# A change to a kernel

A Trainium2 kernel in raw Bass. Each change is traced through the code before it is run; then its result is given, and at the end why.

## The inputs

From the reference program:

~~~python
kernel_name = 'mk_adj_preln_d4_adj_r2_7baa1c'
~~~

The reference program's inputs, by name, type and shape:

~~~text
x: float32 [128, 64, 384]
adj: float32 [128, 64, 64]
L0_gnn_W_left: float32 [2, 384, 384]
L0_gnn_W_right: float32 [2, 384, 384]
L0_gnn_W_lin: float32 [2, 384, 384]
L0_gnn_b_lin: float32 [2, 384]
L0_gnn_ln_a: float32 [2, 384]
L0_gnn_ln_b: float32 [2, 384]
L1_gnn_Wq: float32 [384, 384]
L1_gnn_bq: float32 [384]
L1_gnn_Wk: float32 [384, 384]
L1_gnn_bk: float32 [384]
L1_gnn_Wv: float32 [384, 384]
L1_gnn_bv: float32 [384]
L1_gnn_beta: float32 []
L2_gnn_Wl: float32 [2, 384, 384]
L2_gnn_bl: float32 [2, 384]
L2_gnn_Ws: float32 [2, 384, 384]
L2_gnn_bs: float32 [2, 384]
L2_gnn_Wr: float32 [2, 384, 384]
L2_gnn_br: float32 [2, 384]
L2_gnn_ln_w: float32 [2, 384]
L2_gnn_ln_b: float32 [2, 384]
L3_gnn_Wq: float32 [384, 384]
L3_gnn_Wk: float32 [384, 384]
L3_gnn_Wv: float32 [384, 384]
L3_gnn_bv: float32 [384]
L3_gnn_Wo: float32 [384, 384]
L3_gnn_bo: float32 [384]
~~~

## The kernel

This version passes the check below. Parts that the changes do not touch are left out, as marked.

~~~python
import itertools
from contextlib import ExitStack
import numpy as np
import concourse.bass as bass
from concourse import mybir
F32 = mybir.dt.float32
F32R = mybir.dt.float32r
ALU = mybir.AluOpType
ACT = mybir.ActivationFunctionType
AX = mybir.AxisListType
P = 128
S = 64
H = 384
C = H // P
B = 128
T = 4
GT = T * P
# ... lines 18 to 32 left out
K_ID, K_SIDE, K_TRI = range(3)
PHASES = [
    dict(kind="gnn", mats=(0, 1, 2), wT=2, wN=1, rows=(V_L0B0,), cols=(), norm=None, first=True, second=False),
    dict(kind="gnn", mats=(3, 4, 5), wT=2, wN=1, rows=(V_L0B1, V_L0A1, V_L0N1), cols=(V_L0A0, V_L0N0), norm=True,
         first=False, second=True),
    dict(kind="att1", mats=(7, 6, 8), wT=2, wN=1, rows=(V_BV,), cols=(V_BK, V_BQ), norm=None, first=False,
         second=False),
    dict(kind="gcn", mats=(9, 10, 11), wT=0, wN=3, rows=(V_BL0, V_BS0, V_BR0), cols=(), norm=None, first=True,
         second=False),
    dict(kind="gcn", mats=(12, 13, 14), wT=0, wN=3, rows=(V_BL1, V_BS1, V_BR1, V_G1, V_N1), cols=(V_G0, V_N0),
         norm=True, first=False, second=True),
    dict(kind="att3", mats=(16, 15, 17, 18), wT=2, wN=1, rows=(V_BV3, V_BO3), cols=(), norm=None, first=False,
# ... lines 45 to 47 left out
class Group:
    def __init__(self, turn, p):
        self.turn, self.p = turn, p
    def __add__(self, d):
        return Group(self.turn, self.p + d)
    @property
    def par(self):
        return self.p % 2
    @property
    def index(self):
        return self.turn * 2 + self.p
    @property
    def slot(self):
        return ((self.turn + self.p // 2) % 2) * 2 + self.p % 2
class Steps:
    def __init__(self, sem):
        self.sem, self.per, self.base = sem, 4, LEAD
    def at(self, g, k):
        return g.turn * (2 * self.per) + (g.p * self.per + k + 1 + self.base)
    def next_phase(self):
        self.base += NG * self.per
# ... lines 69 to 77 left out
def graph_layers(nc, x_in, adj, adj_t, w_all, v_all, v_cols, beta, masks, x_mid, z_mid, out):
    x_view = [t.rearrange("(g t p) f -> g p t f", p=P, t=T) for t in (x_in, x_mid, z_mid, out)]
    adjc_view = adj.rearrange("(g t a) q k -> g (a q) t k", t=T, a=2)
    adjt_view = adj_t.rearrange("(g t a) k q -> g (a k) t q", t=T, a=2)
    w_view = w_all.rearrange("m (c p) o -> m p c o", p=P)
    with ExitStack() as ctx:
        def sb(name, shape, dt=F32):
            return ctx.enter_context(nc.sbuf_tensor(name, shape, dt))
        def sem(name):
# ... lines 87 to 93 stand in the diff
        halfs = sb("halfs", [P, 2, T])
        x_ring = sb("x_ring", [P, 4, T, H])
        z_sb = sb("z_sb", [P, T, H])
        def f32r(first, *shape):
# ... lines 98 to 108 stand in the diff
        biasm = sb("biasm", [P, T, S])
        stats = sb("stats", [P, T, 6])
        mv = sb("mv", [P, T, 2])
        ve = sb("ve", [P, T])
        rstd = sb("rstd", [P, T])
        negb = sb("negb", [P, T])
        v_x = sb("v_x", [P, T, 2, PAIRS, 2 * HD + 2])
        ROOM = 17280
        room = sb("room", [P, ROOM])
        psum = ctx.enter_context(nc.psum_tensor("psum", [P, 8, 512], F32))
        pp = [psum[:, b, :] for b in (0, 1)]
        s_bank, tp, ob = psum[:, 2:6, 0:C * S], psum[:, 6, 0:H], psum[:, 7, :]
        at = [0]
        def take(*shape):
            n = int(np.prod(shape))
            view = room[:, at[0]:at[0] + n]
            at[0] += n
            assert at[0] <= ROOM, at[0]
            names = "abcde"[:len(shape)]
            if len(shape) == 1:
                return view
            return view.rearrange(f"p ({' '.join(names)}) -> p {' '.join(names)}",
                                  **dict(zip(names, shape)))
        q_T = take(2, C, GT)
        k_T = take(2, C, GT)
        s_sb = take(2, HEADS, S)
        p_T = take(PAIRS, P)
        o_n = take(2, H)
        mx = take(2, HEADS)
        am = take(2, HEADS)
        sums = take(2, HEADS)
        rinv = take(2, HEADS)
        at[0] = 0
        h_full = take(2, C, GT)
        n_T = take(C, T, 2, 2, S)
        lin = take(2, T, H + 1)
        sides = take(T, 2, S)
        v_sb = take(T, 2, S)
        ut, et = take(T, S), take(T, S)
        d_x = take(T, P)
        y4 = take(T, H)
        bstat4, bmv4 = take(T, 6), take(T, 2)
# ... lines 151 to 157 stand in the diff
        bstat4c, bmv4c = take(T, 6), take(T, 2)
        nmax4 = take(T)
# ... lines 160 to 166 stand in the diff
        boot, mask_in, par_in = sem("boot"), sem("mask_in"), sem("par_in")
        col_in, w_in, w_split = sem("col_in"), sem("w_in"), sem("w_split")
        v_set = sem("v_set")
        blocks_set = sem("blocks_set")
        init_done = sem("init_done")
        A = {n: s.at for n, s in st.items()}
        def done(ins, name):
            return ins.then_inc(st[name].sem, 1)
        def after(eng, name, g, k):
            eng.wait_ge(st[name].sem, A[name](g, k))
        def settle(eng):
            eng.sem_inc(settled, 1)
        def n_parts(ph):
            return ph["wT"] * C + ph["wN"] * T
        def set_per(ph):
# ... lines 182 to 188 stand in the diff
            used += "" if ph["norm"] else "bn ag ve rstd nb z "
# ... lines 190 to 196 stand in the diff
            ld["z_in"].used = bool(ph["norm"])
            ld["adj_in2"].used = kind == "gnn"
            st["pp"].per = n_parts(ph)
            st["evac_n"].per = ph["wN"] * T
            if ph["wT"]:
# ... lines 202 to 207 stand in the diff
            for s in (*st.values(), *ld.values()):
                s.next_phase()
        def reset():
            for s in st.values():
                s.base = LEAD
            for s in ld.values():
                s.base = 1
        def phases():
            reset()
            for n, ph in enumerate(PHASES):
# ... lines 218 to 220 left out
        def enter(eng, n):
            if n and not PHASES[n]["second"]:
                result = st[result_of(PHASES[n - 1])]
                eng.wait_ge(result.sem, result.base)
        def result_of(ph):
            return "z1" if ph["first"] else "xr"
# ... lines 227 to 234 left out
        T_SLOT, N_SLOT, H_SLOT = (0, 1, 2, 3, 4, 5), (6, 10, 11, 12), (7, 8, 9)
# ... lines 236 to 241 left out
        G_SLOT, GH_SLOT = (0, 1, 2, 3, 4, 5, 6, 7, 11, 12, 13, 14), (8, 9, 10)
# ... lines 243 to 248 left out
        def _(sp):
            sp.wait_ge(boot, 1)
            sp.dma_start(x_ring[:, 0], x_view[0][0]).then_inc(ld["x_in"].sem(Group(0, 0)), 16)
            sp.dma_start(mask[:], masks.rearrange("m p f -> p m f")).then_inc(mask_in, 16)
            sp.dma_start(beta_sb[:], beta.to_broadcast([P, 1])).then_inc(mask_in, 16)
            for n, ph in phases():
# ... lines 255 to 258 left out
                def load_x(src, g, index):
                    sp.wait_ge(ld["stored"].sem(g), ld["stored"].at(g + -4))
                    sp.dma_start(x_ring[:, bass.ds(g.slot, 1)].rearrange("p a t f -> p (a t) f"),
                                 src[bass.ds(index, 1)].rearrange("a p t f -> p (a t) f")).then_inc(
                                     ld["x_in"].sem(g), 16)
                def load_z(g, index):
                    after(sp, "th", g + -1, C - 1)
                    sp.dma_start(z_sb[:], zs[bass.ds(index, 1)].rearrange("a p t f -> p (a t) f")).then_inc(
                        ld["z_in"].sem(g), 16)
                def load_adj(ph, g, index):
                    sp.dma_start(adjc[:, g.par], adjc_view[bass.ds(index, 1)].rearrange(
                        "a p t k -> p (a t) k")).then_inc(ld["adj_in"].sem(g), 16)
                    if ph["kind"] == "gnn":
# ... lines 272 to 288 left out
                for i, r in enumerate(ph["rows"]):
                    sp.dma_start(rows[:, i], v_all[r:r + 1, :].to_broadcast([P, H])).then_inc(par_in, 16)
# ... lines 291 to 301 left out
                def body(g, one, two):
# ... lines 303 to 305 left out
                    dst = zs if ph["first"] else xd
# ... lines 307 to 335 left out
        def _(pool):
# ... lines 337 to 344 left out
            for n, ph in phases():
                kind = ph["kind"]
# ... lines 347 to 363 left out
                if kind == "gnn":
                    if ph["first"]:
                        nc.gpsimd.memset(d_x[:], 0.0).then_inc(blocks_set, 1)
                        nc.gpsimd.memset(lin[:, :, :, H:H + 1], 1.0).then_inc(blocks_set, 1)
                        pool.wait_ge(blocks_set, 2)
                    def sides_of(g):
# ... lines 370 to 373 left out
                        side = mask[:, K_SIDE].rearrange("p (s k) -> p s k", k=S)
# ... lines 375 to 389 left out
                            done(nc.gpsimd.tensor_tensor(d_x[r, :, r], et[r], biasc[r, g.par], ALU.mult), "dT")
# ... lines 391 to 393 left out
                        done(nc.gpsimd.tensor_tensor(root4, bmv4[:, :, 1], halfs[:, 0], ALU.pow), "sq")
                    def affine(g, t):
                        after(pool, "z1", g, t)
                        done(nc.gpsimd.tensor_tensor(y4[:, t], y4[:, t], rows[:, 1], ALU.mult), "m1")
                        after(pool, "m1", g, t)
                        done(nc.gpsimd.tensor_tensor(y4[:, t], y4[:, t], rows[:, 2], ALU.add), "m2")
# ... lines 400 to 415 left out
                elif kind.startswith("att"):
                    def shift(g, t):
                        b = t % 2
                        after(pool, "mxr", g, t)
                        if kind == "att3":
                            after(pool, "absr", g, t)
                        done(nc.gpsimd.tensor_tensor(s_sb[:, b], s_sb[:, b],
                                                     mx[:, b].unsqueeze(2).to_broadcast([P, HEADS, S]),
                                                     ALU.subtract), "sub")
                    def weigh(g, t):
                        b = t % 2
                        if kind == "att3":
                            after(pool, "ri", g, t)
                            done(nc.gpsimd.tensor_tensor(s_sb[:, b], s_sb[:, b],
                                                         rinv[:, b].unsqueeze(2).to_broadcast([P, HEADS, S]),
                                                         ALU.mult), "n0")
                    def add_to_x(g, t):
# ... lines 433 to 436 left out
                        if kind == "att1":
                            after(pool, "o", g, t)
                            settle(pool)
                            done(nc.gpsimd.tensor_tensor(x_t, x_t, o_n[:, t % 2], ALU.add), "xr")
                        else:
                            settle(pool)
                            done(nc.gpsimd.tensor_tensor(x_t, x_t, rows[:, 1], ALU.add), "xb")
# ... lines 444 to 456 left out
                        if one:
                            weigh(g + 1, 0)
                            shift(g + 1, 1)
                        add_to_x(g, 3)
                    shift(Group(0, 0), 0)
                    shift(Group(0, 0), 1)
# ... lines 463 to 471 stand in the diff
                        after(pool, "tp", G + -1, 0)
                        after(pool, "sm", G + -1, 0)
                        done(nc.gpsimd.tensor_tensor(dm, es, adjc[:, G.par], ALU.mult), "dd")
                        after(pool, "dd", G, 0)
                        after(pool, "ri", G + -1, 0)
                        eye = mask[:, K_TRI, S:2 * S].unsqueeze(1).to_broadcast([P, T, S])
                        done(nc.gpsimd.tensor_tensor(dj, dm, eye, ALU.mult), "dg")
                    def sigma_of(g):
                        after(pool, "vv", g, 0)
                        after(pool, "nbb", g + -1, 0)
                        after(pool, "z1", g + -1, T - 1)
                        done(nc.gpsimd.tensor_tensor(scl4c, vv4, halfs[:, 1], ALU.pow), "sq")
                    def affine(g, t):
                        after(pool, "z1", g, t)
                        done(nc.gpsimd.tensor_tensor(y4c[:, t], y4c[:, t], rows[:, 3], ALU.mult), "m1")
                        after(pool, "m1", g, t)
                        done(nc.gpsimd.tensor_tensor(y4c[:, t], y4c[:, t], rows[:, 4], ALU.add), "m2")
# ... lines 489 to 503 left out
        def _(pe):
            pe.wait_ge(boot, 1)
            pe.wait_ge(mask_in, 32)
            ident = mask[:, K_ID]
            for n, ph in phases():
                kind = ph["kind"]
                nT, nP = ph["wT"] * C, n_parts(ph)
                if kind == "gnn":
                    def turn_next(g, first=False):
# ... lines 513 to 516 left out
                        for c in range(C):
                            if c == 2:
                                after(pe, "relu", g, 0)
                            elif first:
                                if n:
                                    after(pe, "evac_n", g, -1)
                            elif c == 0:
                                after(pe, "evac_t", g + -1, 2 * C - 1)
                            else:
                                after(pe, "evac_n", g + -1, 0)
                            for t in range(T):
                                mm = nc.tensor.transpose(bank_of(g + 1, H_SLOT[c])[:, t * P:(t + 1) * P],
                                                         z_sb[:, t, c * P:(c + 1) * P], ident)
                            done(mm, "th")
                    def part(G, j, first=False, turned=True):
                        if j == 0:
                            after(pe, "lo", G, C - 1)
# ... lines 534 to 548 left out
                        dst = bank_of(G, slot_of(j))
                        k = 0
                        for c in range(C):
                            for wpart, hpart in ((w_hi, h_hi2), (w_hi, h_lo2), (w_lo, h_hi2)):
                                if j < 2 * C:
                                    m, oc = divmod(j, C)
                                    mm = nc.tensor.matmul(dst, wpart[m][:, c, oc * P:(oc + 1) * P], hpart[G.par][:, c],
                                                          start=(k == 0), stop=(k == 3 * C - 1))
                                else:
                                    t = j - 2 * C
                                    mm = nc.tensor.matmul(dst[:, 0:H], hpart[G.par][:, c, t * P:(t + 1) * P],
# ... lines 560 to 562 left out
                    def score(G):
                        after(pe, "evac_t", G, 2 * C - 1)
                        after(pe, "mu", G + -1, 0)
                        for t in range(T):
                            for c in range(C):
                                for a in (0, 1):
                                    mm = nc.tensor.matmul(
# ... lines 570 to 573 left out
                    def mix(g, t):
                        if t == 0:
                            after(pe, "dT", g, 1)
                        after(pe, "evac_n", g, t)
                        after(pe, "z1", g + -1, t)
                        done(nc.tensor.matmul(psum[:, 4 + t, 0:H + 1], d_x[:, t], lin[:, g.par, t], start=True, stop=True),
                             "cx")
# ... lines 581 to 595 left out
                    if ph["first"]:
                        pe.wait_ge(blocks_set, 2)
# ... lines 598 to 606 left out
                if kind.startswith("att"):
                    third = kind == "att3"
                    part_slot, h_slot = (A3_SLOT, A3H_SLOT) if third else (A1_SLOT, A1H_SLOT)
                    def turn_next(g, c, first=False):
# ... lines 611 to 623 left out
                        dst = pp[c % 2] if first else bank_of(g + 1, h_slot[c])
                        for t in range(T):
                            mm = nc.tensor.transpose(dst[:, t * P:(t + 1) * P], z_sb[:, t, c * P:(c + 1) * P], ident)
                        done(mm, "th")
                    def part(G, j, first=False, turned=True):
# ... lines 629 to 666 left out
                        dst = bank_of(G, part_slot[j])
                        k = 0
                        for c in range(C):
                            for wpart, hpart in ((w_hi, h_hi2), (w_hi, h_lo2), (w_lo, h_hi2)):
                                if j < 2 * C:
                                    m, oc = divmod(j, C)
                                    mm = nc.tensor.matmul(dst, wpart[m][:, c, oc * P:(oc + 1) * P], hpart[G.par][:, c],
                                                          start=(k == 0), stop=(k == 3 * C - 1))
                                else:
                                    t = j - 2 * C
                                    mm = nc.tensor.matmul(dst[:, 0:H], hpart[G.par][:, c, t * P:(t + 1) * P],
# ... lines 678 to 680 left out
                    def score(g, t):
# ... lines 682 to 684 left out
                        for c in range(C):
                            for a in (0, 1):
                                own = slice(t * P + a * S, t * P + (a + 1) * S)
                                for j in range(HC):
                                    r = slice(j * HD, (j + 1) * HD)
                                    mm = nc.tensor.matmul(psum[a * S:(a + 1) * S, 2 + j, c * S:(c + 1) * S],
# ... lines 691 to 693 left out
                    def turn_p(g, t, half):
# ... lines 695 to 697 left out
                        for i in range(3):
                            u = 2 * (3 * half + i)
                            mm = nc.tensor.transpose(tp[:, i * P:(i + 1) * P],
                                                     s_sb[:, t % 2, u:u + 2].rearrange("p h k -> p (h k)"), ident)
                        done(mm, "tp")
                    def mix(g, t):
                        after(pe, "pt", g, 2 * t + 1)
                        after(pe, "evac_n", g, t)
                        after(pe, "olo" if third else "o", g, t - 1)
                        if third:
                            for c, a, v in itertools.product(range(C), (0, 1), (0, 1)):
                                w = 2 * c + v
                                mm = nc.tensor.matmul(
                                    ob[v * S:(v + 1) * S, c * P + a * S:c * P + (a + 1) * S],
                                    v_x[:, t, a, w, 0:2 * HD], p_T[:, w, a * S:(a + 1) * S],
                                    start=True, stop=True, skip_group_check=True)
                        else:
                            width = 2 * HD + 2
                            for w in range(PAIRS):
                                for a in (0, 1):
                                    own = slice(a * S, (a + 1) * S)
                                    mm = nc.tensor.matmul(ob[own, w * width:(w + 1) * width], p_T[:, w, own],
                                                          v_x[:, t, a, w], start=True, stop=True,
                                                          skip_group_check=True)
                        done(mm, "av")
                    def out(g, t, one, two):
# ... lines 724 to 734 left out
                        dst = bank_of(g + 1, Y_SLOT[t])
                        k = 0
                        for c in range(C):
                            for wpart, opart in ((w_hi, o_hi), (w_hi, o_lo), (w_lo, o_hi)):
                                mm = nc.tensor.matmul(dst[:, 0:H], opart[:, b, c * P:(c + 1) * P],
# ... lines 740 to 742 left out
                    def body(g, one, two):
# ... lines 744 to 765 left out
                        mix(g, 1)
# ... lines 767 to 775 left out
                        mix(g, 2)
# ... lines 777 to 782 left out
                        if third:
                            mix(g, 3)
                            project(9)
                        else:
                            project(9)
                            mix(g, 3)
# ... lines 789 to 808 left out
                else:
                    def turn_next(g, first=False):
# ... lines 811 to 814 left out
                        for c in range(C):
                            if c == 2:
                                after(pe, "relu", g, 0)
                            elif not first:
                                after(pe, "evac_n", g + -1, 6 + c)
                            elif n:
                                after(pe, "evac_n", g, -1)
                            for t in range(T):
                                mm = nc.tensor.transpose(bank_of(g + 1, GH_SLOT[c])[:, t * P:(t + 1) * P],
                                                         z_sb[:, t, c * P:(c + 1) * P], ident)
                            done(mm, "th")
# ... lines 826 to 831 stand in the diff
                            else:
                                after(pe, "evac_n", G + -1, 10 + j)
                        elif j < 8 or j >= 10:
                            after(pe, "evac_n", G, j - 2)
                        elif turned:
                            after(pe, "relu", G + 1, j - 7)
                        else:
                            after(pe, "evac_n", G, 15 - j)
# ... lines 840 to 848 stand in the diff
                    def score(G):
                        after(pe, "relu", G, C - 1)
                        after(pe, "ex", G + -1, T - 1)
                        for t in range(T):
                            for c in range(C):
                                for a in (0, 1):
                                    hh = h_full[:, G.par, c, t * P + a * S:t * P + (a + 1) * S]
                                    mm = nc.tensor.matmul(psum[a * S:(a + 1) * S, 2, t * S:(t + 1) * S], hh, hh,
                                                          start=(c == 0), stop=(c == C - 1))
# ... lines 858 to 882 stand in the diff
                            for j in range(2, 6):
                                part(g + 1, j)
                            turn_d(g + 1)
                            part(g + 1, 6)
                            part(g + 1, 7)
                            if two:
                                turn_next(g + 2)
                            for j in range(8, nP):
# ... lines 891 to 898 stand in the diff
                        part(Group(0, 0), j, first=True)
                    turn_d(Group(0, 0))
                    turn_next(Group(0, 1))
                    pe.wait_ge(w_split, 2 * w_total(n))
                    for j in range(8, nP):
                        part(Group(0, 0), j)
# ... lines 905 to 907 left out
        def _(act):
            act.wait_ge(boot, 1)
            for n, ph in phases():
                kind = ph["kind"]
                att = kind.startswith("att")
# ... lines 913 to 915 left out
                def normed(g, t):
                    if ph["norm"]:
                        return
                    if t == 0:
                        after(act, "nb", g, 0)
                        after(act, "th", g + -1, C - 1)
                    settle(act)
                    done(nc.scalar.activation(z_sb[:, t], x_ring[:, bass.ds(g.slot, 1), t].rearrange(
                        "p a f -> p (a f)"), ACT.Identity, bias=negb[:, t:t + 1], scale=rstd[:, t:t + 1]), "z")
                def activate(g, c):
                    after(act, "th", g, c)
                    dst = h_full[:, g.par, c]
                    src = bank_of(g + 1, (H_SLOT if kind == "gnn" else GH_SLOT)[c])
                    if ph["norm"]:
                        ins = nc.scalar.activation(dst, src, ACT.Relu, bias=cols[:, 1, c:c + 1],
                                                   scale=cols[:, 0, c:c + 1])
                    else:
                        ins = nc.scalar.activation(dst, src, ACT.Relu)
                    done(ins, "relu")
                if att:
                    third = kind == "att3"
                    def top_h(g, c, first=False):
                        after(act, "th", g, c)
                        src = pp[c % 2] if first else bank_of(g + 1, (A3H_SLOT if third else A1H_SLOT)[c])
                        done(nc.scalar.activation(h_hi2[g.par][:, c], src, ACT.Relu), "hi")
                    def keep_t(G, j):
                        after(act, "pp", G, j)
                        m, c = divmod(j, C)
                        dst = (k_T, q_T)[m][:, G.par, c]
                        src = bank_of(G, (A3_SLOT if third else A1_SLOT)[j])
                        if third:
                            ins = nc.scalar.activation(dst, src, ACT.Identity)
                        else:
                            ins = nc.scalar.activation(dst, src, ACT.Identity, bias=cols[:, m, c:c + 1])
# ... lines 950 to 953 left out
                    def keep_p(g, t, half):
                        after(act, "tp", g, 2 * t + half)
                        after(act, "av", g, t - 1)
                        done(nc.scalar.activation(p_T[:, 3 * half:3 * half + 3].rearrange("p i q -> p (i q)"), tp,
                                                  ACT.Identity), "pt")
# ... lines 959 to 1018 left out
                elif kind == "gnn":
                    def keep_n(G, j):
                        after(act, "pp", G, j)
                        side, c = divmod(j, C)
# ... lines 1023 to 1025 left out
                    def exps(G):
                        after(act, "t3", G, 0)
                        after(act, "dT", G + -1, 1)
                        done(nc.scalar.activation(et, ut, ACT.Exp, scale=1.0 / TEMPER), "ex")
                    def scaled(g, t):
                        after(act, "nbb", g, 0)
                        if ph["first"]:
                            dst = x_ring[:, bass.ds(g.slot, 1), t].rearrange("p a f -> p (a f)")
                            settle(act)
                        else:
                            after(act, "xr", g + -1, t)
                            dst = y4[:, t]
                        done(nc.scalar.activation(dst, psum[:, 4 + t, 0:H], ACT.Identity, bias=nscl4[:, t:t + 1],
                                                  scale=scl4[:, t:t + 1]), "z1")
# ... lines 1040 to 1076 left out
                else:
                    def exps(G, t):
                        if t == 0:
                            after(act, "um", G, 0)
                            after(act, "dd", G + -1, 0)
                            after(act, "rp", G + -2, 0)
                        done(nc.scalar.activation(es[:, t], psum[:, 2, t * S:(t + 1) * S], ACT.Exp, scale=1.0 / TEMPER,
                                                  bias=nms4[:, G.par, t:t + 1], accum_out=esum4[:, G.par, t:t + 1]), "ex")
                    def scaled(g, t):
                        after(act, "nbb", g, 0)
                        if ph["first"]:
                            dst = x_ring[:, bass.ds(g.slot, 1), t].rearrange("p a f -> p (a f)")
                            settle(act)
                        else:
                            after(act, "xr", g + -1, t)
# ... lines 1092 to 1099 stand in the diff
                            scaled(g, t)
                        if two:
                            for t in range(T):
                                normed(g + 2, t)
                            for c in range(C):
                                activate(g + 2, c)
                    for t in range(T):
                        normed(Group(0, 0), t)
                    enter(act, n)
                    for c in range(C):
# ... lines 1110 to 1115 stand in the diff
                        activate(Group(0, 1), c)
                    sweep(act, body)
                    continue
        @block.vector
        def _(dve):
            dve.wait_ge(boot, 1)
            dve.wait_ge(mask_in, 32)
            for n, ph in phases():
                kind = ph["kind"]
                att = kind.startswith("att")
                def stats_of(g, *halves):
                    if ph["norm"]:
                        return
                    for half in halves:
                        if half == 0:
                            dve.wait_ge(ld["x_in"].sem(g), ld["x_in"].at(g))
                            after(dve, "ag", g, -1)
                            settle(dve)
                        for t in (2 * half, 2 * half + 1):
                            done(nc.vector.bn_stats(stats[:, t], x_ring[:, bass.ds(g.slot, 1), t].rearrange(
                                "p a f -> p (a f)")), "bn")
                        if half == 1:
                            after(dve, "bn", g, T - 1)
                            after(dve, "nb", g, -1)
                            settle(dve)
# ... lines 1141 to 1145 left out
                def shift_of(g):
# ... lines 1147 to 1150 left out
                    done(nc.vector.scalar_tensor_tensor(out=negb[:], in0=mv[:, :, 0], scalar=-1.0, in1=rstd[:],
                                                        op0=ALU.mult, op1=ALU.mult), "nb")
                def split(g, c):
                    src = h_full[:, g.par, c]
                    after(dve, "relu", g, c)
                    hi, lo = h_hi2[g.par], h_lo2[g.par]
                    done(nc.vector.tensor_copy(hi[:, c], src), "hi")
                    after(dve, "hi", g, c)
                    done(nc.vector.tensor_tensor(lo[:, c], src, hi[:, c].bitcast(F32), ALU.subtract), "lo")
                def keep_nat(g, i):
                    m, t = divmod(i, T)
                    if kind == "gnn":
                        after(dve, "pp", g, 2 * C + i)
                        src = bank_of(g, slot_of(2 * C + i))[:, 0:H]
                        dst = lin[:, g.par, t, 0:H]
                    else:
                        after(dve, "pp", g, i)
                        src = bank_of(g, G_SLOT[i])[:, 0:H]
                        dst = lin3[:, g.par, m, t]
                    done(nc.vector.tensor_tensor(dst, src, rows[:, m], ALU.add), "evac_n")
                def split_w(n, m):
                    k = w_total(n - 1) + m + 1
                    dve.wait_ge(w_in, 16 * k)
                    nc.vector.tensor_copy(w_hi[m][:], w_raw[:]).then_inc(w_split, 1)
                    dve.wait_ge(w_split, 2 * k - 1)
                    nc.vector.tensor_tensor(w_lo[m][:], w_raw[:], w_hi[m][:].bitcast(F32),
# ... lines 1177 to 1185 left out
                if att:
                    scale = SCALE1 if kind == "att1" else SCALE3
                    third = kind == "att3"
                    def low_h(g, c, first=False):
                        after(dve, "hi", g, c)
                        src = pp[c % 2] if first else bank_of(g + 1, (A3H_SLOT if third else A1H_SLOT)[c])
# ... lines 1192 to 1194 left out
                    def keep_v(g, t):
                        after(dve, "pp", g, 2 * C + t)
                        after(dve, "av", g + -1, t)
                        src = bank_of(g, (A3_SLOT if third else A1_SLOT)[2 * C + t])
# ... lines 1199 to 1240 left out
                            done(nc.vector.tensor_reduce(sums[:, b], s_sb[:, b], AX.X, ALU.add), "sm")
# ... lines 1242 to 1263 left out
                    def add_x(g, t):
# ... lines 1265 to 1269 left out
                        src = bank_of(g + 1, Y_SLOT[t])[:, 0:H]
                        done(nc.vector.tensor_tensor(x_t, src, x_t, ALU.add), "xr")
                    def body(g, one, two):
                        def low(c):
# ... lines 1274 to 1338 left out
                elif kind == "gnn":
# ... lines 1340 to 1352 left out
                        done(nc.vector.tensor_scalar(rden4, psum[:, 4:8, H], 1e-10, 1e-3, ALU.add, ALU.mult), "rp")
# ... lines 1354 to 1365 left out
                    def scores_of(G):
                        after(dve, "s", G, 0)
                        after(dve, "aup", G, 1)
                        after(dve, "t3", G + -1, 0)
                        done(nc.vector.tensor_tensor(v_sb.rearrange("p t s k -> p (t s k)"), psum[:, 2, :],
                                                     sides.rearrange("p t s k -> p (t s k)"), ALU.mult), "mu")
                        after(dve, "mu", G, 0)
                        after(dve, "ex", G + -1, 0)
                        done(nc.vector.tensor_tensor(ut, v_sb[:, :, 0], v_sb[:, :, 1], ALU.add), "t3")
                    def add_x(g, t):
# ... lines 1376 to 1378 left out
                        after(dve, "m2", g, t)
                        settle(dve)
                        done(nc.vector.scalar_tensor_tensor(out=x_t, in0=y4[:, t], scalar=0.0, in1=x_t, op0=ALU.max,
                                                            op1=ALU.add), "xr")
                    def body(g, one, two):
# ... lines 1384 to 1402 left out
                        if two:
                            split(g + 2, 0)
                            split(g + 2, 1)
                        if one:
                            keep_nat(g + 1, 1)
                        if two:
                            split(g + 2, 2)
# ... lines 1410 to 1418 left out
                    for c in range(C):
                        split(Group(0, 0), c)
# ... lines 1421 to 1425 left out
                    keep_nat(Group(0, 0), 0)
                    scores_of(Group(0, 0))
                    for c in range(C):
                        split(Group(0, 1), c)
                    for i in (1, 2, 3):
                        keep_nat(Group(0, 0), i)
# ... lines 1432 to 1445 stand in the diff
                        after(dve, "bs", g, T - 1)
                        after(dve, "nbb", g + -1, 0)
                        after(dve, "vv", g + -1, 0)
                        settle(dve)
                        for t in range(T):
                            done(nc.vector.bn_aggr(bmv4c[:, t], bstat4c[:, t]), "ba")
                        after(dve, "rr", g + -1, 0)
                        done(nc.vector.scalar_tensor_tensor(out=rden4c, in0=esum4[:, g.par], scalar=1e-10,
                                                            in1=dsum4[:, g.par], op0=ALU.mult, op1=ALU.add), "rp")
                        after(dve, "rp", g, 0)
                        done(nc.vector.tensor_tensor(rsq4, rden4c, rden4c, ALU.mult), "rr")
                        after(dve, "rr", g, 0)
                        after(dve, "ba", g, T - 1)
                        after(dve, "sq", g + -1, 0)
                        done(nc.vector.scalar_tensor_tensor(out=vv4, in0=rsq4, scalar=1e-12, in1=bmv4c[:, :, 1],
                                                            op0=ALU.mult, op1=ALU.add), "vv")
                    def scale_of(g):
                        after(dve, "sq", g, 0)
                        after(dve, "z1", g + -1, T - 1)
                        done(nc.vector.scalar_tensor_tensor(out=nscl4c, in0=bmv4c[:, :, 0], scalar=-1.0, in1=scl4c,
                                                            op0=ALU.mult, op1=ALU.mult), "nbb")
                    def top_of(G):
                        after(dve, "s", G, 0)
                        after(dve, "um", G + -1, 0)
                        done(nc.vector.tensor_reduce(nmax4, psum[:, 2, 0:T * S].rearrange("p (t k) -> p t k", k=S), AX.X,
                                                     ALU.max, negate=True), "nm")
                        after(dve, "nm", G, 0)
                        after(dve, "ex", G + -2, T - 1)
                        done(nc.vector.tensor_scalar(nms4[:, G.par], nmax4, 1.0 / TEMPER, None, ALU.mult), "um")
                    def sums_of(G):
                        after(dve, "dd", G, 0)
                        after(dve, "rp", G + -2, 0)
                        done(nc.vector.tensor_reduce(dsum4[:, G.par], dm, AX.X, ALU.add), "sm")
                        after(dve, "dg", G, 0)
                        after(dve, "cc", G + -2, T - 1)
# ... lines 1481 to 1492 stand in the diff
                            dve.wait_ge(ld["x_in"].sem(g), ld["x_in"].at(g))
                        after(dve, "m2", g, t)
                        settle(dve)
                        done(nc.vector.scalar_tensor_tensor(out=x_t, in0=y4c[:, t], scalar=0.0, in1=x_t, op0=ALU.max,
                                                            op1=ALU.add), "xr")
                    def body(g, one, two):
# ... lines 1499 to 1502 left out
                        def turned(c):
                            if two:
                                split(g + 2, c)
                        def added(*ts):
                            if ph["second"]:
                                for t in ts:
                                    add_x(g, t)
                        if two:
                            stats_of(g + 2, 0)
                        nat(0)
                        for t in range(T):
                            gather(g, t)
                        nat(1)
                        if one:
                            top_of(g + 1)
                        variance(g)
                        next_w(g, 0, one)
                        nat(2)
                        if two:
                            stats_of(g + 2, 1)
# ... lines 1523 to 1553 left out
                    for c in range(C):
                        split(Group(0, 0), c)
# ... lines 1556 to 1565 left out
                    for c in range(C):
                        split(Group(0, 1), c)
# ... lines 1568 to 1571 left out
def _masks():
# ... lines 1573 to 1575 left out
    m[K_SIDE] = np.concatenate([k <= q, k > q], axis=1)
    m[K_TRI] = np.concatenate([k < q, k == q], axis=1)
# ... lines 1578 to 1617 left out
~~~

## The check

Each version is built for the chip and then run in the instruction-level simulator with its race detector on. The run must end, and the outputs must be finite and agree with the reference within bounds. A version can fail by a data race, a semaphore race, a deadlock, NaN or inf, wrong values, a read of memory that it has not written, or a refusal by the build. The simulator fills memory that was never written with NaN and refuses most reads of bytes that still belong to an earlier tile.

## Change 1, to the kernel above

~~~diff
--- before.py
+++ after.py
@@ -87,7 +87,7 @@
             return ctx.enter_context(nc.semaphore(name))
         mask = sb("mask", [P, 3, P])
         w_raw = sb("w_raw", [P, C, H])
-        fast = sb("fast", [P, 8 * C * H + 4 * C * GT + 4 * H], F32R)
+        fast = sb("fast", [P, 8 * C * H + 4 * C * (GT + S) + 4 * H], F32R)
         rows = sb("rows", [P, 5, H])
         cols_all = sb("cols_all", [P, len(COLS), C])
         beta_sb = sb("beta_sb", [P, 1])
@@ -98,11 +98,12 @@
             view = fast[:, first:first + int(np.prod(shape))]
             names = "abcde"[:len(shape)]
             return view.rearrange(f"p ({' '.join(names)}) -> p {' '.join(names)}", **dict(zip(names, shape)))
-        WM, HM = C * H, C * GT
+        WM, HM = C * H, C * (GT + S)
         w_hi = [f32r(m * WM, C, H) for m in range(4)]
         w_lo = [f32r((4 + m) * WM, C, H) for m in range(4)]
-        h_hi2 = [f32r(8 * WM + p * HM, C, GT) for p in (0, 1)]
-        h_lo2 = [f32r(8 * WM + (2 + p) * HM, C, GT) for p in (0, 1)]
+        h_hi9 = [f32r(8 * WM + p * HM, C, GT + S) for p in (0, 1)]
+        h_lo9 = [f32r(8 * WM + (2 + p) * HM, C, GT + S) for p in (0, 1)]
+        h_hi2, h_lo2 = [u[:, :, 0:GT] for u in h_hi9], [u[:, :, 0:GT] for u in h_lo9]
         o_hi, o_lo = (f32r(8 * WM + 4 * HM + p * 2 * H, 2, H) for p in (0, 1))
         adjc = sb("adjc", [P, 2, T, S])
         biasc = sb("biasc", [P, 2, T, S])
@@ -151,7 +152,7 @@
         root4, rden4, den4, scl4, nscl4 = (take(T) for _ in range(5))
         at[0] = 2 * C * GT
         lin3 = take(2, 3, T, H)
-        d_x2 = take(2, T, P)
+        d_x2 = take(2, T, S)
         es, dm, dj = take(T, S), take(T, S), take(T, S)
         c4 = take(T, H)
         y4c = take(T, H)
@@ -160,7 +161,7 @@
         nms4, esum4, dsum4, diag4 = (take(2, T) for _ in range(4))
         rden4c, rsq4, vv4, scl4c, nscl4c = (take(T) for _ in range(5))
         names = ("bn ag ve rstd nb z relu hi lo pp evac_t evac_n s stt mxr absr sub ex sm ri n0 tp pt av o "
-                 "olo y xr xb bm bm2 aup alt t1 t2 t3 um nm dd dg dT dT2 cx cc bs ba rp rr vv sq dn rc nbb z1 m1 m2 m3 th mu").split()
+                 "olo y xr xb bm bm2 aup alt t1 t2 t3 um nm dd dg dT dT2 cx cc bs ba rp rr vv sq dn rc nbb z1 m1 m2 m3 th mu ninth fs").split()
         st = {n: Steps(sem(f"{n}_done")) for n in names}
         ld = {n: Loads([sem(f"{n}_even"), sem(f"{n}_odd")]) for n in "x_in z_in adj_in adj_in2 stored".split()}
         settled = sem("settled")
@@ -182,7 +183,7 @@
             kind = ph["kind"]
             used = "th hi lo pp evac_n s ex tp " + {
                 "gnn": "relu evac_t aup mu t3 dT cx bs ba rp sq dn rc nbb z1 ",
-                "gcn": "relu um nm dd dg sm ri dT cx cc bs ba rp rr vv sq nbb z1 ",
+                "gcn": "relu ninth fs um nm dd dg sm ri dT cx cc bs ba rp rr vv sq nbb z1 ",
                 "att1": "evac_t stt mxr sub ri pt av o xr bm bm2 ",
                 "att3": "evac_t stt mxr absr sub sm rc ri n0 pt av o olo y xb xr ",
             }[kind]
@@ -190,7 +191,7 @@
             used += "m1 m2 xr " if ph["second"] else ""
             used = [name for name in used.split() if kind != "gnn" or name != "tp"]
             whole = "ve rstd nb bm bm2 " + {"gnn": "s mu t3 ex rp sq dn rc nbb",
-                                            "gcn": "s nm um dd dg sm ri tp rp rr vv sq nbb"}.get(kind, "")
+                                            "gcn": "ninth s nm um dd dg sm ri tp rp rr vv sq nbb"}.get(kind, "")
             for name, s in st.items():
                 s.per = 0 if name not in used else C if name in ("relu", "hi", "lo", "th") else \
                     1 if name in whole.split() else T
@@ -202,6 +203,8 @@
                 st["evac_t"].per = ph["wT"] * C
             if kind == "gnn":
                 st["aup"].per = st["dT"].per = 2
+            if kind == "gcn":
+                st["dT"].per, st["cx"].per, st["fs"].per = 3, 2, 2
             if kind.startswith("att"):
                 st["tp"].per = st["pt"].per = 2 * T
         def end_phase():
@@ -463,9 +466,6 @@
                     pool.wait_ge(par_in, par_total(n))
                     weigh(Group(0, 0), 0)
                 else:
-                    if ph["first"]:
-                        nc.gpsimd.memset(d_x2[:], 0.0).then_inc(blocks_set, 1)
-                        pool.wait_ge(blocks_set, 3)
                     def attend(G):
                         pool.wait_ge(ld["adj_in"].sem(G), ld["adj_in"].at(G))
                         after(pool, "ex", G, T - 1)
@@ -826,6 +826,8 @@
                     def part(G, j, first=False, turned=True):
                         if j == 0:
                             after(pe, "lo", G, C - 1)
+                        if j == 3 * T - 1:
+                            after(pe, "ninth", G, 0)
                         if j < 2:
                             if first:
                                 after(pe, "relu", G, 1 + j)
@@ -840,9 +842,10 @@
                         dst = bank_of(G, G_SLOT[j])
                         m, t = divmod(j, T)
                         k = 0
+                        first_row = t * P + (S if m == 2 else 0)
                         for c in range(C):
-                            for wpart, hpart in ((w_hi, h_hi2), (w_hi, h_lo2), (w_lo, h_hi2)):
-                                mm = nc.tensor.matmul(dst[:, 0:H], hpart[G.par][:, c, t * P:(t + 1) * P],
+                            for wpart, hpart in ((w_hi, h_hi9), (w_hi, h_lo9), (w_lo, h_hi9)):
+                                mm = nc.tensor.matmul(dst[:, 0:H], hpart[G.par][:, c, first_row:first_row + P],
                                                       wpart[m][:, c, :], start=(k == 0), stop=(k == 3 * C - 1))
                                 k += 1
                         done(mm, "pp")
@@ -858,25 +861,42 @@
                         done(mm, "s")
                     def turn_d(G):
                         after(pe, "dd", G, 0)
-                        after(pe, "dT", G + -1, T - 1)
+                        after(pe, "dT", G + -1, 2)
                         for t in range(T):
                             for a in (0, 1):
                                 mm = nc.tensor.matmul(psum[a * S:(a + 1) * S, 3, t * S:(t + 1) * S], dm[:, t],
                                                       ident[:, a * S:(a + 1) * S], start=True, stop=True)
                         done(mm, "tp")
-                    def mix(g, t):
-                        if t == 0:
-                            after(pe, "dT", g, T - 1)
-                        after(pe, "evac_n", g, 2 * T + t)
-                        after(pe, "cc", g + -1, t)
-                        nc.tensor.matmul(psum[:, 4 + t, 0:H], d_x2[:, 0, t], lin3[:, g.par, 0, t], start=True, stop=False)
-                        done(nc.tensor.matmul(psum[:, 4 + t, 0:H], d_x2[:, 1, t], lin3[:, g.par, 2, t], start=False,
-                                              stop=True), "cx")
+                    def upper(g, t, a, first):
+                        r = slice(a * S, (a + 1) * S)
+                        return nc.tensor.matmul(psum[r, 4 + t, 0:H], d_x2[r, 0, t], lin3[r, g.par, 0, t], start=first,
+                                                stop=not first, skip_group_check=True)
+                    def lower(g, t, a, first):
+                        r = slice((1 - a) * S, (2 - a) * S)
+                        return nc.tensor.matmul(psum[a * S:(a + 1) * S, 4 + t, 0:H], d_x2[r, 1, t],
+                                                lin3[r, g.par, 2, (t - 1 + a) % T], start=first, stop=not first,
+                                                skip_group_check=True)
+                    def mix(g):
+                        after(pe, "dT", g, 2)
+                        after(pe, "evac_n", g, 3 * T - 1)
+                        after(pe, "cc", g + -1, T - 1)
+                        settle(pe)
+                        for t, u in ((0, 2), (1, 3)):
+                            upper(g, t, 0, True)
+                            upper(g, t, 1, True)
+                            lower(g, u, 0, True)
+                            done(lower(g, u, 1, True), "fs")
+                        for k, (t, u) in enumerate(((2, 0), (3, 1))):
+                            after(pe, "fs", g, k)
+                            settle(pe)
+                            upper(g, t, 0, False)
+                            upper(g, t, 1, False)
+                            lower(g, u, 0, False)
+                            done(lower(g, u, 1, False), "cx")
                     def body(g, one, two):
                         if one:
                             part(g + 1, 0)
-                        for t in range(T):
-                            mix(g, t)
+                        mix(g)
                         if one:
                             part(g + 1, 1)
                             score(g + 1)
@@ -891,8 +911,6 @@
                                 part(g + 1, j, turned=two)
                     turn_next(Group(0, 0), first=True)
                     enter(pe, n)
-                    if ph["first"]:
-                        pe.wait_ge(blocks_set, 3)
                     score(Group(0, 0))
                     for j in range(8):
                         pe.wait_ge(w_split, 2 * (w_total(n - 1) + j // T + 1))
@@ -1092,8 +1110,14 @@
                             dst = y4c[:, t]
                         done(nc.scalar.activation(dst, c4[:, t], ACT.Identity, bias=nscl4c[:, t:t + 1],
                                                   scale=scl4c[:, t:t + 1]), "z1")
+                    def ninth_graph(G):
+                        after(act, "lo", G, C - 1)
+                        nc.scalar.activation(h_hi9[G.par][:, :, GT:], h_hi9[G.par][:, :, 0:S].bitcast(F32), ACT.Identity)
+                        done(nc.scalar.activation(h_lo9[G.par][:, :, GT:], h_lo9[G.par][:, :, 0:S].bitcast(F32),
+                                                  ACT.Identity), "ninth")
                     def body(g, one, two):
                         if one:
+                            ninth_graph(g + 1)
                             for t in range(T):
                                 exps(g + 1, t)
                         for t in range(T):
@@ -1110,6 +1134,7 @@
                         activate(Group(0, 0), c)
                     for t in range(T):
                         exps(Group(0, 0), t)
+                    ninth_graph(Group(0, 0))
                     for t in range(T):
                         normed(Group(0, 1), t)
                     for c in range(C):
@@ -1432,14 +1457,15 @@
                     sweep(dve, body)
                     continue
                 else:
-                    def gather(g, t):
-                        after(dve, "cx", g, t)
+                    def gather(g, k):
+                        t = (0, 2, 1, 3)[k]
+                        after(dve, "cx", g, k // 2)
                         after(dve, "z1", g + -1, t)
                         done(nc.vector.scalar_tensor_tensor(out=c4[:, t], in0=lin3[:, g.par, 1, t],
                                                             scalar=diag4[:, g.par, t:t + 1], in1=psum[:, 4 + t, 0:H],
                                                             op0=ALU.mult, op1=ALU.add), "cc")
-                        after(dve, "cc", g, t)
-                        if t == 0:
+                        after(dve, "cc", g, k)
+                        if k == 0:
                             after(dve, "ba", g + -1, T - 1)
                         done(nc.vector.bn_stats(bstat4c[:, t], c4[:, t]), "bs")
                     def variance(g):
@@ -1481,12 +1507,15 @@
                         done(nc.vector.tensor_reduce(diag4[:, G.par], dj, AX.X, ALU.add), "ri")
                     def keep_d(G, side):
                         after(dve, "tp", G, 0)
-                        half = (mask[:, K_TRI, 0:S], mask[:, K_SIDE, S:2 * S])[side]
-                        for a in (0, 1):
-                            r = slice(a * S, (a + 1) * S)
-                            done(nc.vector.tensor_tensor(
-                                d_x2[r, side, :, r], psum[r, 3, 0:T * S].rearrange("p (t k) -> p t k", k=S),
-                                half[r].unsqueeze(1).to_broadcast([S, T, S]), ALU.mult), "dT")
+                        d_T = psum[:, 3, 0:T * S].rearrange("p (t k) -> p t k", k=S)
+                        if side == 0:
+                            done(nc.vector.tensor_tensor(d_x2[:, 0], d_T, mask[:, K_TRI, 0:S].unsqueeze(1).to_broadcast(
+                                [P, T, S]), ALU.mult), "dT")
+                            return
+                        below = mask[:, K_SIDE, S:2 * S].unsqueeze(1).to_broadcast([P, T, S])
+                        top, low = slice(0, S), slice(S, 2 * S)
+                        for src, dst in ((top, low), (low, top)):
+                            done(nc.vector.tensor_tensor(d_x2[dst, 1], d_T[src], below[src], ALU.mult), "dT")
                     def add_x(g, t):
                         x_t = x_ring[:, bass.ds(g.slot, 1), t].rearrange("p a f -> p (a f)")
                         if t == 0:
~~~

### Trace

1. The diff by hunks.
 - `fast` grows, and `HM` becomes C * (GT + S). `h_hi9`/`h_lo9` are [P, 3, 576], and `h_hi2`/`h_lo2` are their first 512 columns.
 - `d_x2` shrinks to [P, 2, T, S].
 - Semaphores `ninth` and `fs` are added. In gcn, `dT`, `cx` and `fs` have per = 3, 2, 2, and `ninth` has 1.
 - Pool's memset of `d_x2` and both waits for `blocks_set` 3 go.
 - PE `part`: m == 2 reads from column t*P + 64, and j == 11 waits `ninth`.
 - `turn_d` waits `dT` 2. `mix` becomes sixteen 64-row matmuls into banks 4 to 7.
 - ACT gains `ninth_graph`.
 - DVE `gather` visits t in order 0, 2, 1, 3. `keep_d` writes the compact layout, with side 1 swapped between halves.

2. Space. `fast` is 9216 + 4*1728 + 1536 = 17664 words, 3072 bytes more than before. The printed tensors, with v_x taken at six pairs of 66 words, come to about 202.5 kB. The Trainium skill's SBUF page gives about 208 KiB usable (212992 bytes), leaving near 10 kB. `room` keeps its size and the gcn carve loses 512 words.

3. Moved carves. `d_x2` begins at 3072 + 9216 = 12288 and now ends at 12800, so `es` is at 12800..13056. The gnn carve has y4 ending near 12808, then the statistics. Does a live gnn buffer meet `es`? The phases are gnn, gnn, att1, gcn, gcn, att3. The att carve ends near word 9312, so a whole att1 phase separates the users. Closed.

4. Who writes `d_x2` now that the memset is gone? `keep_d` side 0 writes all 128 partitions of `d_x2[:, 0]` with T*S elements. Side 1 writes `low` from `top` and `top` from `low`, so every byte is covered. That makes 1 + 2 = 3 increments, matching per 3. `mix` waits `dT` index 2, the third. The removed waits only protected the zeros.

5. Legality of the swap. `d_T[src]` is PSUM and `below[src]` is SBUF, both on the same 64 partitions; the output starts at 64 or 0. Only one tensor input is PSUM, and only one is SBUF, so the two-SBUF-quadrant hazard is absent. The output is F32 in SBUF.

6. Values of the shifted linear. For m = 2, t = 0 the columns are 64..191: rows 0..63 are graph (0,1), rows 64..127 are graph (1,0). For t = 3 the columns are 448..575, whose last 64 are the copy of columns 0..63, graph (0,0). `lower(g, t, 0)` takes rows 64..127 of index (t - 1) % 4: t = 0 gives 3, graph (0,0); t = 2 gives 1, graph (2,0). `lower(g, t, 1)` takes rows 0..63 of index t, graph (t,1). `d_x2[low, 1]` holds graph 0's matrix and `d_x2[top, 1]` graph 1's, matching. `upper` uses unswapped rows with side 0. All sums agree with the old block-diagonal product.

7. Accumulation in banks 4..7. First round: upper 0, lower 2, upper 1, lower 3, each with start=True. Second round: upper 2, lower 0, upper 3, lower 1, with start=False. Bank 4 gets upper on both halves, then lower on both. Each start clears only its bank and two quadrants, by the skill's PSUM page; the halves are quadrants 0-1 and 2-3. No start falls on a bank between its two contributions.

8. Row tiles. Does any bank x quadrant take two row tiles at once? In bank 4, `upper(0,0)` is row tile 0 to quadrants 0-1 and `upper(0,1)` is row tile 64 to quadrants 2-3. The same bank is shared, but at disjoint quadrants. The PSUM page quotes AWS against different row tiles in one bank, while its measured error is for one bank x quadrant. The second contribution, `lower(0,0)`, comes from row tile 64 into quadrants 0-1; it follows `after(pe, "fs", g, 0)`, whose increment sits on `lower(g, 2, 1, True)`. Matmuls complete in order, so upper 0 and lower 2 are finished. `fs` 1 covers banks 5 and 7. Same-quadrant reuse is closed; same-bank sharing remains a small exposure.

9. Gather. k = 0, 1 wait `cx` 0 and read banks 4, 6; the increment on lower 0 follows upper 2. k = 2, 3 wait `cx` 1 and read banks 5, 7. PE may be writing 5 and 7 while DVE reads 4 and 6, which are different banks. `cc` increments in k order and `after(dve, "cc", g, k)` fits. The next `mix` waits for cc T - 1, all four. `z1` is waited by t, and ACT's z1 of the previous group needs no later gather.

10. Does waiting for evac_n 11 at the start of `mix` lock? The four gathers are adjacent in DVE's body, and the old fourth one already needed evac_n 11. Nothing that could supply it lies between them. Closed.

11. `ninth_graph(G)`. It waits `lo` G, C - 1. For group 0, DVE's first splits supply it; for group 1, the prologue splits; for a middle g + 1, the previous body's `turned` calls. In `body` ACT then goes on to exps, whose `um` comes later on DVE, so the new wait adds no cycle there. PE part 11 waits `ninth`; parts 8 to 10 end at column 448 and need none of it.

12. Overwrite of the copied tail. Readers of parity G - 2 are part 11. `lo` G follows relu G, which follows th G, and PE issued that transpose after part(G - 2, 11), completing in order. The other way, split(G + 2) overwrites columns 0..63 that `ninth_graph(G)` reads. Its relu depends on th G + 2, issued after part(G, 11), which waited `ninth`. Only the second ACT copy increments; ScalarE is strict FIFO by the skill's PSUM page, and the two copies are disjoint. Outputs are F32R views, as `top_h` also writes, and the inputs hold already rounded values.

13. `d_x2` reuse. `keep_d(g + 1)` waits `tp`, incremented by `turn_d(g + 1)`, which PE issues after `mix(g)`. PE's in-order completion covers the reads. `turn_d` in turn waits all three `dT` of the earlier group before rewriting bank 3.

14. Forecast. Counts, indices, coverage and order all close. The riskiest new access is the second-round matmul from the opposite row tile into a filled quadrant; `after(pe, "fs", g, k)` closes it. What remains is a stricter bank rule for row tiles at disjoint quadrants, and the call sites of `keep_d`, which are left out. The version is expected to pass.

Verdict before the run: it passes the check (chance of passing: 82 in 100).

### Result

The version passed the check. It also gave the right result on a Trainium2 chip.

## Why change 1 passed

A near version failed with a data race:

~~~text
PsumBankConflict: PSUM bank conflict (core 0): PE WRITE(psum) and the earlier PE WRITE(psum) both use PSUM bank 6, partitions 0-31, and nothing orders them: the earlier instruction is PE instruction #8656 and engine PE is only synchronized with PE instructions through #8644. PSUM collision: two Tensor Engine matmuls from different row tiles (stationary operands at SBUF partitions 64 and 0, tiling mode 64x64) write the same PSUM bank quadrant (partitions 0-63 and 0-63) without ordering. The PE array runs different row tiles of one tiling mode concurrently; on trn2 this is NRT error 1004 (PSUM_COLLISION) at 4 or more fp32 columns per matmul and silently wrong sums at 1-2 columns.
[cut]
~~~

From that version to this one (the hunks that bear on the fault; 2 others are left out):

~~~diff
--- before.py
+++ after.py
@@ -162,5 +162,5 @@
         rden4c, rsq4, vv4, scl4c, nscl4c = (take(T) for _ in range(5))
         names = ("bn ag ve rstd nb z relu hi lo pp evac_t evac_n s stt mxr absr sub ex sm ri n0 tp pt av o "
-                 "olo y xr xb bm bm2 aup alt t1 t2 t3 um nm dd dg dT dT2 cx cc bs ba rp rr vv sq dn rc nbb z1 m1 m2 m3 th mu ninth").split()
+                 "olo y xr xb bm bm2 aup alt t1 t2 t3 um nm dd dg dT dT2 cx cc bs ba rp rr vv sq dn rc nbb z1 m1 m2 m3 th mu ninth fs").split()
         st = {n: Steps(sem(f"{n}_done")) for n in names}
         ld = {n: Loads([sem(f"{n}_even"), sem(f"{n}_odd")]) for n in "x_in z_in adj_in adj_in2 stored".split()}
@@ -184,5 +184,5 @@
             used = "th hi lo pp evac_n s ex tp " + {
                 "gnn": "relu evac_t aup mu t3 dT cx bs ba rp sq dn rc nbb z1 ",
-                "gcn": "relu ninth um nm dd dg sm ri dT cx cc bs ba rp rr vv sq nbb z1 ",
+                "gcn": "relu ninth fs um nm dd dg sm ri dT cx cc bs ba rp rr vv sq nbb z1 ",
                 "att1": "evac_t stt mxr sub ri pt av o xr bm bm2 ",
                 "att3": "evac_t stt mxr absr sub sm rc ri n0 pt av o olo y xb xr ",
@@ -205,5 +205,5 @@
                 st["aup"].per = st["dT"].per = 2
             if kind == "gcn":
-                st["dT"].per, st["cx"].per = 3, 2
+                st["dT"].per, st["cx"].per, st["fs"].per = 3, 2, 2
             if kind.startswith("att"):
                 st["tp"].per = st["pt"].per = 2 * T
@@ -881,10 +881,13 @@
                         after(pe, "evac_n", g, 3 * T - 1)
                         after(pe, "cc", g + -1, T - 1)
+                        settle(pe)
                         for t, u in ((0, 2), (1, 3)):
                             upper(g, t, 0, True)
                             upper(g, t, 1, True)
                             lower(g, u, 0, True)
-                            lower(g, u, 1, True)
-                        for t, u in ((2, 0), (3, 1)):
+                            done(lower(g, u, 1, True), "fs")
+                        for k, (t, u) in enumerate(((2, 0), (3, 1))):
+                            after(pe, "fs", g, k)
+                            settle(pe)
                             upper(g, t, 0, False)
                             upper(g, t, 1, False)
~~~

The easiest place to break is the second round of `mix`. In bank 6 (4 + t, t = 2), `lower(g, 2, 0, True)` has its stationary operand at partition 64 and writes partitions 0-63. `upper(g, 2, 0, False)` has its operand at partition 0 and writes the same partitions.

The deciding rule is in the message and the Trainium skill's PSUM page: two TensorE writes from different row tiles of one tiling mode into one bank and quadrant must be ordered. The page measures error 1004 at four or more fp32 columns, and each matmul here writes 384.

The near version ran both rounds with no wait between them. Its message names bank 6, operands at 64 and 0, partitions 0-63 on both sides. It does not print the source lines, so this pair is likely the one it caught.

The passing version puts `fs` on the last matmul of each pair in the first round, `done(lower(g, u, 1, True), "fs")`. It then waits with `after(pe, "fs", g, k)` before the matching second-round pair. `fs` 0 covers banks 4 and 6, and `fs` 1 covers 5 and 7. Within a round, the opposite row tiles that share a bank write disjoint quadrants.

The trace in hindsight. The forecast was right. Step 8 decided it: it asked whether two row tiles meet in one bank and quadrant, and closed that with the `fs` wait. The near version's message shows the hazard there is real. The result settles step 8's doubt for this kernel: different row tiles in one bank at disjoint quadrants passed the check and gave the right result on the chip. Step 11 rested on `turned` calls in left-out lines, step 10 partly on left-out `evac_n` producers, and steps 13 and 14 on unseen `keep_d` call sites; the pass bears those out for this version.

To carry over. When full-height matmuls are split into 64-row tiles that accumulate into one PSUM bank, list for each bank and quadrant the row tile of every write, and look for a completion wait wherever the row tile changes.
